# A change to a kernel

A Trainium2 kernel in raw Bass. Each change is traced through the code before it is run; then its result is given, and at the end why.

## The inputs

From the reference program:

~~~python
kernel_name = 'mk_seq_preln_d1_jaxref_r8_e7e0e7'
~~~

The reference program's inputs, by name, type and shape:

~~~text
L0_attn_x: float32 [8, 512, 128]
L0_attn_Wq: float32 [128, 1024]
L0_attn_bq: float32 [1024]
L0_attn_Wkv: float32 [128, 2048]
L0_attn_bkv: float32 [2048]
L0_attn_Wo: float32 [1024, 128]
L0_attn_bo: float32 [128]
L0_ffn_w1s: float32 [128, 512]
L0_ffn_w2s: float32 [128, 512]
L0_ffn_w3s: float32 [512, 128]
L0_ffn_W1: float32 [8, 128, 512]
L0_ffn_W2: float32 [8, 128, 512]
L0_ffn_W3: float32 [8, 512, 128]
L0_ffn_Wg: float32 [128, 8]
~~~

## The kernel

This version passes the check below. Parts that the changes do not touch are left out, as marked.

~~~python
from contextlib import ExitStack
import concourse.bass as bass
from concourse import mybir
F32 = mybir.dt.float32
F32R = mybir.dt.float32r
BF16 = mybir.dt.bfloat16
F16 = mybir.dt.float16
U32 = mybir.dt.uint32
I32 = mybir.dt.int32
ALU = mybir.AluOpType
ACT = mybir.ActivationFunctionType
AX_X = mybir.AxisListType.X
P = 128
BATCH, SEQ, EMB = 8, 512, 128
HEADS, DHEAD = 16, 64
HALF = DHEAD // 2
GROUP = P // HALF
GROUPS = HEADS // GROUP
QT = SEQ // P
UNITS = [[(0, 0), (1, 0), (1, 1)], [(2, k) for k in range(3)], [(3, k) for k in range(4)]]
NU = len(UNITS)
STEPS = GROUP * NU
BSTEPS = GROUPS * STEPS
GW = GROUP * DHEAD
TILES = BATCH * QT
EPS = 1e-5
EXPERTS, INTER = 8, 512
TOKENS = BATCH * SEQ
ROW = EMB + 1
NOBODY = TOKENS
RTILES = TILES + EXPERTS - 1
SLOTS = RTILES * P
CHUNK = INTER // P
RING = 8
AHEAD = 2
# ... lines 36 to 41 stand in the diff
def chunks_of(hg, last=False):
    kinds = [OT0, OT1, WO]
    kinds += [] if last and hg == GROUPS - 1 else [QB, V01, V23]
    kinds += [] if last and hg >= GROUPS - 2 else [KA, KB, QA]
    kinds += {1: [BACK, LN2] if last else [BACK, LN2, LNT], 2: [LG]}.get(hg, [])
    return sorted(kinds, key=lambda k: (SLOT_OF[k], -k))
def chunks_before(hg, kind, last=False):
    return sum(len(chunks_of(i, last)) for i in range(hg)) + chunks_of(hg, last).index(kind)
CHUNKS_PER_BATCH = sum(len(chunks_of(i)) for i in range(GROUPS))
assert CHUNKS_PER_BATCH % 2 == 0
def chunk_at(b, hg, kind, last=False):
# ... lines 53 to 59 left out
def attention(nc, ctx, x, wqk, wv, wo, bqk, bv, bo, tables, x_res, xn2, logits, xt2_all, zeros_to, consts):
    def sb(name, shape, dt):
        return ctx.enter_context(nc.sbuf_tensor(name, shape, dt))
    def sem(name):
        return ctx.enter_context(nc.semaphore(name))
    NG = GROUPS
    wqk_hi = sb("wqk_hi", [P, NG, 4, P], F16)
    wqk_lo = sb("wqk_lo", [P, NG, 4, P], F16)
    wv_hi = sb("wv_hi", [P, NG, GW], F16)
    wv_lo = sb("wv_lo", [P, NG, GW], F16)
    wo_hi = sb("wo_hi", [P, 2 * NG, EMB], F16)
    wo_lo = sb("wo_lo", [P, 2 * NG, EMB], F16)
    wo_raw = xn2[:, :, :].rearrange("p t r -> p (t r)")[:, 0:2 * NG * EMB].rearrange("p (g m) -> p g m", m=EMB)
    rope = sb("rope", [P, 2, 2, 2, SEQ], F32)
    bqk_s = sb("bqk_s", [P, NG, 4], F32)
# ... lines 75 to 82 stand in the diff
    stats = sb("stats", [P, QT, 6], F32)
    mv = sb("mv", [P, QT, 2], F32)
    veps = sb("veps", [P, QT], F32)
    mhalf = sb("mhalf", [P, QT], F32)
    wait_pad = sb("wait_pad", [P, 1], F32)
    rstd = sb("rstd", [P, QT], F32)
    xn = sb("xn", [P, QT, EMB], F32)
# ... lines 90 to 92 left out
    rstd2 = sb("rstd2", [P, QT], F32)
    xn2_t = sb("xn2_t", [P, QT, EMB], F32)
    xt2 = sb("xt2", [P, SEQ], F32)
    wg_s = sb("wg_s", [P, EXPERTS], F32)
    xt_hi = sb("xt_hi", [P, 2, SEQ], F16)
    xt_lo = sb("xt_lo", [P, 2, SEQ], F16)
    k_half = sb("k_half", [P, 2, SEQ], F32)
# ... lines 100 to 115 stand in the diff
    w_down, wo_down = (down[:, i:i + 1].bitcast(F32) for i in range(2))
    w_pieces = ((wqk_hi, wqk_lo, 0, 1), (wv_hi, wv_lo, 0, 1), (wqk_hi, wqk_lo, 1, 2), (wqk_hi, wqk_lo, 2, NG), (wv_hi, wv_lo, 1, NG))
    def w_piece(k):
        hi, lo, g0, g1 = w_pieces[k]
        first, wide = (0, 4 * P) if hi is wqk_hi else (NG * 4 * P, GW)
# ... lines 121 to 126 stand in the diff
    negmax = sb("negmax", [P, 2, QT, GROUP], F32)
    rowsum = sb("rowsum", [P, 2, QT, GROUP], F32)
    recip = sb("recip", [P, QT, GROUP], F32)
    o_sb = sb("o_sb", [P, QT, GW], F32)
    ot_hi = sb("ot_hi", [P, 2, QT, P], F16)
    ot_lo = sb("ot_lo", [P, 2, QT, P], F16)
    with ExitStack() as pctx:
        ps_s = pctx.enter_context(nc.psum_tensor("ps_s", [P, 2, 512], F32))
        ps_pt = pctx.enter_context(nc.psum_tensor("ps_pt", [P, 2, 512], F32))
        ps_o = pctx.enter_context(nc.psum_tensor("ps_o", [P, 2, 2, GW], F32))
        ps_m = pctx.enter_context(nc.psum_tensor("ps_m", [P, 2, 512], F32))
        in_qkv = sem("in_qkv")
        in_rope = sem("in_rope")
        in_w = sem("in_w")
# ... lines 141 to 146 left out
        wsplit = sem("wsplit")
# ... lines 148 to 166 left out
        rhi = sem("rhi")
        rlo = sem("rlo")
        stacked = [sem(f"stacked{h}") for h in range(GROUP)]
        wsum = sem("wsum")
        wnorm = sem("wnorm")
        scaling = sem("scaling")
        scaled = sem("scaled")
        wosum = sem("wosum")
# ... lines 175 to 181 stand in the diff
        maxed = sem("maxed")
        expd = sem("expd")
        turned = sem("turned")
        pthi = sem("pthi")
        ptlo = sem("ptlo")
        pvd = sem("pvd")
# ... lines 188 to 197 left out
        def tiles_of(u):
            blocks = UNITS[u]
            return [(i, slice(P * min(n for n, b in enumerate(blocks) if b[0] == i),
                              P * (1 + max(n for n, b in enumerate(blocks) if b[0] == i))))
                    for i in sorted({b[0] for b in blocks})]
        def place(j):
            return j % NU, (j % STEPS) // NU, (j // STEPS) % 2
        @block.sync
        def _(sp):
            xr = x.rearrange("b (t p) e -> p (b t) e", p=P)
            sp.dma_start(x_res[:, QT:2 * QT, :], xr[:, 0:QT, :]).then_inc(in_x0, 16)
            sp.dma_start(w_raw[:, 0:4 * NG * P], wqk).then_inc(in_qkv, 16)
            sp.dma_start(w_raw[:, 4 * NG * P:4 * NG * P + NG * GW], wv).then_inc(in_qkv, 16)
            sp.dma_start(ident[:, :], tables["ident"]).then_inc(in_qkv, 16)
# ... lines 212 to 218 stand in the diff
            for name in next_consts:
                sp.dma_start(consts[name][:, :], tables[name]).then_inc(in_next, 16)
            sp.dma_start(x_res[:, 2 * QT:, :], xr[:, QT:, :]).then_inc(in_x, 16)
            def stack_head(G, h):
                used = STEPS * (G - 1) + NU * (h + 1)
                if not isinstance(G, int):
                    used = sp.snap(used)
                if h == 0:
                    sp.wait_ge(rlo, 2 * G + 2)
# ... lines 228 to 237 stand in the diff
            def save_xn2(b):
                dst = xn2[:, bass.ds(b * QT, QT), 0:EMB] if isinstance(b, int) else xn2_slot(b)
                x_off = b * (P * SEQ) if isinstance(b, int) else sp.snap(b * (P * SEQ))
                sp.wait_ge(ln2, 13 * b + 13)
                sp.dma_start(dst, xn2_t[:, :, :]).then_inc(xn2_saved, 16)
                x_dst = bass.AP(tensor=xt2_all.tensor, offset=x_off, ap=[[SEQ, P], [1, SEQ]])
# ... lines 244 to 248 left out
            def batch(b, last):
                for hg in range(NG - 1 if last else NG):
                    for h in range(GROUP):
# ... lines 252 to 256 left out
            for h in range(GROUP):
# ... lines 258 to 267 left out
        def _(pool):
            nc.gpsimd.memset(mhalf[:, :], -0.5).then_inc(const, 1)
            nc.gpsimd.memset(ones_f[:, :], 1.0).then_inc(const, 1)
# ... lines 271 to 277 left out
            def rstd_of(b):
                if 0 < b:
                    pool.wait_ge(ln, 13 * b + 8)
                    nc.gpsimd.tensor_scalar(veps[:, :], mv[:, :, 1], EPS, X_UP ** -2, ALU.add, ALU.mult).then_inc(ln, 1)
                pool.wait_ge(ln, 13 * b + 9)
                nc.gpsimd.tensor_tensor(rstd[:, :], veps[:, :], mhalf[:, :], ALU.pow).then_inc(ln_rstd, 1)
            def rstd2_of(b):
                if b < BATCH:
                    pool.wait_ge(ln2, 13 * b + 8)
                    nc.gpsimd.tensor_scalar(veps2[:, :], mv2[:, :, 1], EPS, 1.0, ALU.add, ALU.mult).then_inc(ln2, 1)
                pool.wait_ge(ln2, 13 * b + 9)
                nc.gpsimd.tensor_tensor(rstd2[:, :], veps2[:, :], mhalf[:, :], ALU.pow).then_inc(ln2_rstd, 1)
            def normalised(out, slot, mv, rstd, ln, ln_rstd, n):
# ... lines 291 to 295 left out
                nc.gpsimd.tensor_tensor(out[:, :, :], out[:, :, :], by_row(rstd[:, :]), ALU.mult).then_inc(ln, 2)
# ... lines 297 to 305 left out
            def k_products(G):
                for ab in range(2):
                    pool.wait_ge(kbd, 2 * G + ab + 1)
                    nc.gpsimd.tensor_tensor(prod[:, 0, ab, :, :], k_half[:, ab:ab + 1, :].broadcast_to([P, 2, SEQ]),
                                            rope[:, 0, ab, :, :], ALU.mult).then_inc(kmul, 1)
            def q_first(G):
                pool.wait_ge(qad, G - 1)
                pool.wait_ge(radd, 2 * G)
                nc.gpsimd.tensor_tensor(prod[:, 1, 0, :, :], qa_half[:, :].unsqueeze(1).broadcast_to([P, 2, SEQ]),
                                        rope[:, 1, 0, :, :], ALU.mult).then_inc(qam, 1)
            def rotate(G, kq):
                if kq:
                    pool.wait_ge(qam, G)
                pool.wait_ge(qmul if kq else kmul, G + 3 if kq else 2 * G + 2)
                pool.wait_ge(rlo, 2 * (G - 1) + kq + 1)
                nc.gpsimd.tensor_tensor(rot[:, kq, :, :], prod[:, kq, 0, :, :], prod[:, kq, 1, :, :],
                                        ALU.add).then_inc(radd, 1)
# ... lines 323 to 340 stand in the diff
                high(G, 1)
                q_low(G)
                if norm is not None:
                    norm_rows(norm)
                if next_k:
                    q_first(G + 1)
# ... lines 347 to 350 left out
                    rotate(G + 1, 0)
                    high(G + 1, 0)
                    k_low(G + 1)
            def batch(b, last):
                for hg in range(NG):
                    if not (last and hg == NG - 1):
# ... lines 357 to 363 stand in the diff
            high(1, 0)
            k_low(1)
            for b in range(BATCH):
                batch(b, b == BATCH - 1)
            rstd2_of(BATCH)
        @block.scalar
        def _(act):
# ... lines 371 to 377 stand in the diff
            def xt_high(b, at):
                m, bank = at
                act.wait_ge(chunk, m + 1)
                nc.scalar.copy(xt_hi[:, b % 2, :], ps_m[:, bank, :]).then_inc(xt_h, 1)
            def xt2_copy(b, at):
                m, bank = at
                act.wait_ge(chunk, m + 1)
                act.wait_ge(xt2_saved, 16 * b + 16)
                nc.scalar.copy(xt2[:, :], ps_m[:, bank, :]).then_inc(xt2d, 1)
            def high(G, kq):
                act.wait_ge(radd, 2 * G + kq + 1)
                nc.scalar.copy(halves[G % 2][:, :, kq, :], rot[:, kq, :, :]).then_inc(rhi, 1)
            def k_bias(G, ab, hg, at, first):
                m, bank = at
                act.wait_ge(chunk, m + 1)
                if not first:
                    act.wait_ge(kmul, 2 * (G - 1) + ab + 1)
                nc.scalar.activation(k_half[:, ab, :], ps_m[:, bank, :], ACT.Identity, bias=bqk_s[:, hg, ab:ab + 1]).then_inc(kbd, 1)
            def q_bias(G, hg, at):
# ... lines 397 to 399 left out
                nc.scalar.activation(qa_half[:, :], ps_m[:, bank, :], ACT.Identity, bias=bqk_s[:, hg, QA:QA + 1]).then_inc(qad, 1)
            def v_first(G, c, par, at, first):
                m, bank = at
                act.wait_ge(chunk, m + 1)
                if not first:
                    act.wait_ge(pvd, STEPS * (G - 1) + 3)
                nc.scalar.activation(v_parts[:, par, 0, 2 * c:2 * c + 2, :].rearrange("p t d -> p (t d)"), ps_m[:, bank, :],
                                     ACT.Copy, scale=V_DOWN).then_inc(v1, 1)
            def exp(n, j):
                u, h, par = place(j)
# ... lines 410 to 416 stand in the diff
                u = j % NU
                act.wait_ge(turned, n + 4)
                act.wait_ge(pvd, n + 1)
                nc.scalar.copy(pt_hi[u][:, :, :].rearrange("p k q -> p (k q)"),
                               ps_pt[:, j % 2, 0:len(UNITS[u]) * P]).then_inc(pthi, 1)
            def ot_copy(c, at):
                m, bank = at
                act.wait_ge(chunk, m + 1)
                nc.scalar.copy(ot_hi[:, :, 2 * c:2 * c + 2, :].rearrange("p f t q -> p f (t q)"),
                               ps_m[:, bank, :].rearrange("p (f q) -> p f q", f=2)).then_inc(otd, 1)
# ... lines 427 to 447 left out
                                k_bias(G + 1, kind, (hg + 2) % NG, chunk_at(b, hg, kind, last), False)
                        if hg == 1 and t == SLOT_OF[LN2]:
                            xt2_copy(b, chunk_at(b, hg, LN2, last))
                        if hg == 1 and not last and t == SLOT_OF[LNT]:
                            xt_high(b + 1, chunk_at(b, hg, LNT, last))
            xt_high(0, first_chunk(0))
# ... lines 454 to 468 stand in the diff
            for ab in range(2):
                k_bias(1, ab, 1, first_chunk(8 + ab), False)
            high(0, 1)
            for k in range(3, len(w_pieces)):
                w_high(k)
            act.wait_ge(woscaled, 1)
            nc.scalar.activation(wo_hi[:, :, :], wo_raw, ACT.Copy, scale=wo_up).then_inc(woh, 1)
# ... lines 476 to 484 left out
        def _(dve):
# ... lines 486 to 499 left out
            def ln_veps(n, mv, veps, ln, shrink):
                dve.wait_ge(ln, 13 * n + 8)
                nc.vector.tensor_scalar(veps[:, :], mv[:, :, 1], EPS, shrink, ALU.add, ALU.mult).then_inc(ln, 1)
            def ln_apply(slot, n, out, mv, rstd, ln, ln_rstd):
                dve.wait_ge(ln_rstd, n + 1)
                xs = x_res[:, bass.ds(slot * QT, QT), :]
                for t in range(QT):
                    nc.vector.tensor_scalar(out[:, t, :], xs[:, t, :], mv[:, t, 0:1], rstd[:, t:t + 1],
                                            ALU.subtract, ALU.mult).then_inc(ln, 1)
            def take_logits(b, at):
                m, bank = at
                dve.wait_ge(chunk, m + 1)
                nc.vector.tensor_copy(logits[:, bass.ds(b * QT, QT), :].rearrange("p t e -> p (t e)"),
                                      ps_m[:, bank, 0:QT * EXPERTS]).then_inc(lgd, 1)
            def xt_low(b, bank):
                dve.wait_ge(xt_h, b + 1)
                nc.vector.tensor_tensor(xt_lo[:, b % 2, :], ps_m[:, bank, :], xt_hi[:, b % 2, :], ALU.subtract).then_inc(xt_l, 1)
            def q_products(G, ab, hg, at, first):
                m, bank = at
                dve.wait_ge(chunk, m + 1)
                if not first:
                    dve.wait_ge(radd, 2 * G)
                nc.vector.scalar_tensor_tensor(
# ... lines 523 to 535 stand in the diff
                    if i:
                        dve.wait_ge(ready, min(i, 4))
                    kinds = {} if then is None else {"op1": then}
                    nc.vector.tensor_scalar(out, src, x, y, op, **kinds).then_inc(ready, 1)
                dve.wait_ge(ready, 6)
                nc.vector.tensor_scalar(down[:, k:k + 1], n[4], 23, None, ALU.logical_shift_left).then_inc(ready, 1)
                nc.vector.tensor_scalar(up[:, k:k + 1], n[5], 23, None, ALU.logical_shift_left).then_inc(ready, 1)
                dve.wait_ge(ready, 8)
            def w_low(k):
                hi, lo, raw = w_piece(k)
                dve.wait_ge(wsplit_hi, k + 1)
                nc.vector.scalar_tensor_tensor(out=lo, in0=raw, scalar=w_up, in1=hi, op0=ALU.mult, op1=ALU.subtract).then_inc(wsplit, 1)
            def v_low(G, c, par, bank):
                dve.wait_ge(v1, 2 * G + c + 1)
                vp = v_parts[:, par, :, 2 * c:2 * c + 2, :].rearrange("p k t d -> p k (t d)")
                nc.vector.scalar_tensor_tensor(out=vp[:, 1, :], in0=ps_m[:, bank, :], scalar=V_DOWN, in1=vp[:, 0, :],
                                               op0=ALU.mult, op1=ALU.subtract).then_inc(v2, 1)
# ... lines 553 to 560 stand in the diff
                dve.wait_ge(pthi, n + 1)
                nc.vector.tensor_tensor(pt_lo[u][:, :, :].rearrange("p k q -> p (k q)"), ps_pt[:, j % 2, 0:len(UNITS[u]) * P],
                                        pt_hi[u][:, :, :].rearrange("p k q -> p (k q)"), ALU.subtract).then_inc(ptlo, 1)
            def reciprocals(g, par):
                dve.wait_ge(expd, STEPS * g + STEPS + 3)
                nc.vector.reciprocal(recip[:, :, :], rowsum[:, par, :, :]).then_inc(rec, 1)
                dve.wait_ge(rec, g + 1)
            def normalise(g, c):
                dve.wait_ge(pvd, STEPS * g + (STEPS - NU + 1 if c == 0 else STEPS) + 3)
                nc.vector.tensor_tensor(
                    o_sb[:, 2 * c:2 * c + 2, :].rearrange("p t (h d) -> p (t h) d", d=DHEAD),
                    ps_o[:, c, :, :].rearrange("p t (h d) -> p (t h) d", d=DHEAD),
                    recip[:, 2 * c:2 * c + 2, :].rearrange("p t h -> p (t h)").unsqueeze(2).broadcast_to([P, 2 * GROUP, DHEAD]),
                    ALU.mult).then_inc(normed, 1)
            def ot_low(G, c, at):
# ... lines 576 to 578 left out
                nc.vector.tensor_tensor(ot_lo[:, :, 2 * c:2 * c + 2, :].rearrange("p f t q -> p f (t q)"),
                                        ps_m[:, bank, :].rearrange("p (f q) -> p f q", f=2), hi, ALU.subtract).then_inc(otl, 1)
            def accumulate(hg, ordinal, at):
                m, bank = at
                dve.wait_ge(chunk, m + 1)
                if hg == 0:
                    nc.vector.tensor_scalar(acc[:, :], ps_m[:, bank, :], bias_col[:, :], None, ALU.add).then_inc(added, 1)
                else:
                    dve.wait_ge(added, ordinal + 1)
                    nc.vector.tensor_tensor(acc[:, :], ps_m[:, bank, :], acc[:, :], ALU.add).then_inc(added, 1)
            def residual(slot, at):
# ... lines 590 to 592 left out
                nc.vector.scalar_tensor_tensor(out=xs, in0=ps_m[:, bank, :], scalar=o_down[:, :], in1=xs, op0=ALU.mult,
                                               op1=ALU.add).then_inc(resd, 1)
# ... lines 595 to 628 left out
                        if hg == 2 and t == SLOT_OF[LG]:
                            take_logits(b, chunk_at(b, hg, LG, last))
                        if hg == 0 and t == 3 and not last:
                            ln_stats(b + 2, b + 1, stats, mv, ln)
                        if hg == 1 and not last and t == SLOT_OF[LNT]:
                            xt_low(b + 1, chunk_at(b, hg, LNT, last)[1])
            dve.wait_ge(in_x0, 16)
# ... lines 636 to 653 stand in the diff
            for c in range(2):
                v_low(0, c, 0, first_chunk(5 + c)[1])
            for kq in range(2):
                dve.wait_ge(qmul if kq else kmul, 2)
                nc.vector.tensor_tensor(rot[:, kq, :, :], prod[:, kq, 0, :, :], prod[:, kq, 1, :, :], ALU.add).then_inc(radd, 1)
# ... lines 659 to 670 stand in the diff
            dve.wait_ge(bsum, 1)
            nc.vector.scalar_tensor_tensor(out=bias_col[:, :], in0=ps_s[:, 0, 0:1], scalar=bo_s[:, :], in1=o_up[:, :],
                                           op0=ALU.add, op1=ALU.mult).then_inc(biased, 1)
            dve.wait_ge(woh, 1)
            nc.vector.scalar_tensor_tensor(out=wo_lo[:, :, :], in0=wo_raw, scalar=wo_up, in1=wo_hi[:, :, :],
                                           op0=ALU.mult, op1=ALU.subtract).then_inc(wol, 1)
            for n in range(3):
# ... lines 678 to 694 left out
        def _(pe):
# ... lines 696 to 730 left out
            def project_qk(kind, hg, bank, x):
                split3(ps_m[:, bank, :], wqk_hi[:, hg, kind, :], wqk_lo[:, hg, kind, :], xt_hi[:, x, :], xt_lo[:, x, :]).then_inc(chunk, 1)
            def project_v(c, hg, bank, x):
                for u in range(2):
                    t = 2 * c + u
                    last = split3(ps_m[:, bank, u * GW:(u + 1) * GW], xt_hi[:, x, t * P:(t + 1) * P], xt_lo[:, x, t * P:(t + 1) * P],
# ... lines 737 to 744 left out
            def turn_x(b, xn, ln, bank):
                pe.wait_ge(ln, 13 * b + 13)
                for t in range(QT):
                    last = nc.tensor.transpose(ps_m[:, bank, t * P:(t + 1) * P], xn[:, t, :], ident[:, :])
                last.then_inc(chunk, 1)
            def router(b, bank):
                pe.wait_ge(xt2d, b + 1)
                for t in range(QT):
                    last = nc.tensor.matmul(ps_m[:, bank, t * EXPERTS:(t + 1) * EXPERTS], xt2[:, t * P:(t + 1) * P], wg_s[:, :],
                                            start=True, stop=True)
                last.then_inc(chunk, 1)
            def turn_o(c, n_norm, bank):
                pe.wait_ge(normed, n_norm)
                for u in range(2):
                    for f in range(2):
                        k = 2 * f + u
                        last = nc.tensor.transpose(ps_m[:, bank, k * P:(k + 1) * P], o_sb[:, 2 * c + u, f * P:(f + 1) * P], ident[:, :])
                last.then_inc(chunk, 1)
            def out_project(hg, f, bank):
                w = 2 * hg + f
                return split3(ps_m[:, bank, :], wo_hi[:, w, :], wo_lo[:, w, :], ot_hi[:, f, :, :].rearrange("p t q -> p (t q)"),
                              ot_lo[:, f, :, :].rearrange("p t q -> p (t q)"), start=(f == 0), stop=(f == 1))
            def turn_back(bank):
                for t in range(QT):
                    last = nc.tensor.transpose(ps_m[:, bank, t * P:(t + 1) * P], acc[:, t * P:(t + 1) * P], ident[:, :])
                last.then_inc(chunk, 1)
            def scores(n, j, g):
# ... lines 772 to 787 stand in the diff
                pe.wait_ge(expd, n + 4)
                pe.wait_ge(ptlo, n + 1)
                for k in range(len(UNITS[u])):
                    last = nc.tensor.transpose(ps_pt[:, j % 2, k * P:(k + 1) * P], probs[u][:, k * P:(k + 1) * P], ident[:, :])
                last.then_inc(turned, 1)
            def values(n, j, g):
                u, h, par = place(j)
# ... lines 795 to 799 left out
                for blk, (i, k) in enumerate(UNITS[u]):
                    out = ps_o[:, i // 2, i % 2, h * DHEAD:(h + 1) * DHEAD]
                    for pt, parts in ((pt_hi[u], (0, 1)), (pt_lo[u], (0,))):
                        for v in parts:
                            last = nc.tensor.matmul(out, pt[:, blk, :], v_parts[:, par, v, k, h * DHEAD:(h + 1) * DHEAD],
# ... lines 805 to 841 left out
                                issue(kind, g, hg, b, chunk_at(b, hg, kind, last)[1])
                        if t == SLOT_OF[WO] - 1:
                            bank_read(WO, g, hg, b, last)
                            pe.wait_ge(otl, 2 * g + 2)
                            out_project((hg + NG - 1) % NG, 0, wo_bank)
                        values(n, j, g)
# ... lines 848 to 855 stand in the diff
            for m, (kind, hg, read, value) in enumerate((
                    (KB, 0, xt_l, 1), (QA, 0, kbd, 1), (QB, 0, kbd, 2), (V01, 0, qmul, 1),
                    (V23, 0, qmul, 2), (QA, 1, v2, 1), (KA, 1, v2, 2), (KB, 1, qmul, 3))):
                if kind == V01:
                    pe.wait_ge(wsplit, 2)
                if kind == QA and hg == 1:
# ... lines 862 to 868 stand in the diff
            pe.wait_ge(wosum, 1)
            nc.tensor.matmul(ps_s[:, 1, 0:1], ones_f[:, :], w_sum[:, 1:2], start=True, stop=True).then_inc(wonorm, 1)
            pe.wait_ge(wsplit, len(w_pieces))
            pe.wait_ge(biased, 1)
            pe.wait_ge(wol, 1)
            for n in range(3):
# ... lines 875 to 891 left out
def mixture(nc, ctx, x_res, xn2, logits, xt2_all, routed, base, w_shared, w_experts, consts, out):
    def sb(name, shape, dt):
        return ctx.enter_context(nc.sbuf_tensor(name, shape, dt))
    def sem(name):
        return ctx.enter_context(nc.semaphore(name))
    E, T = EXPERTS, TILES
    WALL = 3 * INTER
    PIECE = INTER // 2
    ws_hi = sb("ws_hi", [P, WALL], F32R)
    ws_lo = sb("ws_lo", [P, WALL], F32R)
    w_raw = sb("w_raw", [P, 2, WALL], F32)
    we = sb("we", [P, 2, E, WALL], F32R)
    we_hi, we_lo = we[:, 0, :, :], we[:, 1, :, :]
    ident, tri, ones, rev, tile_no, token_no = (consts[n] for n in ("ident", "tri", "ones_b", "rev", "tile_no", "token_no"))
# ... lines 906 to 920 left out
    xt_raw = sb("xt_raw", [P, 2, SEQ], F32)
    xt_hi = sb("fxt_hi", [P, 2, SEQ], F32R)
    xt_lo = sb("fxt_lo", [P, 2, SEQ], F32R)
# ... lines 924 to 938 left out
    in_w = [sem(f"fin_w{i}") for i in range(2)]
# ... lines 940 to 984 left out
    def _(sp):
        for v in range(2):
# ... lines 987 to 989 left out
            sp.dma_start(w_raw[:, v, :], w_experts[v]).then_inc(in_w[v], 16)
# ... lines 991 to 994 left out
        def pair(k, last):
            for v in range(2):
                b = 2 * k + v
                if not last:
                    e_off = (b + 2) * (P * WALL)
                    x_off = (b + 3) * (P * SEQ)
                    sp.wait_ge(sxl, b + 1)
                    sp.dma_start(xt_raw[:, v, :], bass.AP(tensor=xt2_all.tensor, offset=x_off, ap=[[SEQ, P], [1, SEQ]])
                                 ).then_inc(in_x[v], 16)
                    sp.wait_ge(wlo, b + 1)
                    sp.dma_start(w_raw[:, v, :], bass.AP(tensor=w_experts.tensor, offset=e_off, ap=[[WALL, P], [1, WALL]])
                                 ).then_inc(in_w[v], 16)
            for v in range(2):
                b = 2 * k + v
                dst, src = base[bass.ds(b * SEQ, SEQ), :], x_res[:, bass.ds((b + 1) * QT, QT), :]
                dst = dst.rearrange("(t p) e -> p t e", p=P)
# ... lines 1011 to 1013 left out
                sp.dma_start(dst, src).then_inc(based, 16)
# ... lines 1015 to 1031 left out
    def _(pool):
        nc.gpsimd.memset(yt[:, 1, :], 0.0).then_inc(zero, 1)
        pool.wait_ge(slotted, 2)
        for b in range(BATCH):
# ... lines 1036 to 1040 left out
            for first in range(0, WALL, PIECE):
                part = slice(first, first + PIECE)
                ins = nc.gpsimd.tensor_tensor(we_lo[:, b, part], w_raw[:, b % 2, part], we_hi[:, b, part].bitcast(F32), ALU.subtract)
# ... lines 1044 to 1072 left out
    def _(act):
# ... lines 1074 to 1087 left out
        def w_high(k, v):
            act.wait_ge(in_w[v], 16 * k + 16)
            e = 2 * k + v
            nc.scalar.copy(we_hi[:, bass.ds(e, 1), :].rearrange("p o w -> p (o w)"), w_raw[:, v, :]).then_inc(whi, 1)
# ... lines 1092 to 1142 left out
    def _(dve):
# ... lines 1144 to 1161 left out
        link(V.tensor_reduce(top[:, :], lg, AX_X, ALU.max))
        link(V.tensor_tensor(hit[:, :, :], lg, by_t(top), ALU.is_equal))
        link(V.tensor_tensor(hit[:, :, :], hit[:, :, :], by_e(rev), ALU.mult))
        link(V.tensor_reduce(top[:, :], hit[:, :, :], AX_X, ALU.max))
# ... lines 1166 to 1175 left out
        src, d = 0, 1
        while d < T:
            V.tensor_copy(cum[1 - src][:, :, 0:d], cum[src][:, :, 0:d])
            link(V.tensor_tensor(cum[1 - src][:, :, d:], cum[src][:, :, d:], cum[src][:, :, 0:T - d], ALU.add))
            src, d = 1 - src, 2 * d
        link(V.tensor_tensor(excl[:, :, :], counts, cum[src][:, :, :], ALU.subtract))
        link(V.tensor_scalar(count_i[:, :], cum[src][:, :, T - 1], float(P - 1), None, ALU.add))
# ... lines 1183 to 1185 left out
        while d < E:
            V.tensor_copy(ends[1 - esrc][:, 0:d], ends[esrc][:, 0:d])
            link(V.tensor_tensor(ends[1 - esrc][:, d:], ends[esrc][:, d:], ends[esrc][:, 0:E - d], ALU.add))
# ... lines 1189 to 1191 left out
        link(V.scalar_tensor_tensor(out=hit[:, :, :], in0=by_e(starts), scalar=float(P), in1=hit[:, :, :],
                                    op0=ALU.mult, op1=ALU.add))
        link(V.tensor_tensor(hit[:, :, :], hit[:, :, :], hot[:, :, :], ALU.mult))
        link(V.tensor_reduce(slot_f[:, :], hit[:, :, :], AX_X, ALU.add))
# ... lines 1196 to 1199 left out
        link(V.tensor_reduce(owner_f[:, :], past[:, :, :], AX_X, ALU.add))
        V.tensor_scalar(owner[:, :], owner_f[:, :], float(E - 1), None, ALU.min).then_inc(owned, 1)
        def multiply(s, p):
            dve.wait_ge(sg, s + 1)
            V.tensor_tensor(hid[:, p, :], ps_h[:, p, 1, :], gate[:, p, :], ALU.mult).then_inc(shm, 1)
# ... lines 1205 to 1207 left out
        def add_shared(b):
            dve.wait_ge(syt, b + 3)
            xs = x_res[:, bass.ds((b + 1) * QT, QT), :].rearrange("p t e -> p (t e)")
            V.tensor_tensor(xs, ps_t[:, :], xs, ALU.add).then_inc(sr, 1)
# ... lines 1212 to 1234 left out
        def row_multiply(j, v):
            dve.wait_ge(rg, j + 1)
            V.tensor_tensor(hid[:, v % 2, :], ps_h[:, v % 2, 1, :], gate[:, v % 2, :], ALU.mult).then_inc(rhm, 1)
# ... lines 1238 to 1240 left out
        def add_rows(j, k, v):
            dve.wait_ge(ry, j + 1)
            dve.wait_ge(gin[v], 16 * k + 16)
            V.tensor_tensor(res[:, v, :], ps_y[:, v % 2, 0:EMB], res[:, v, :], ALU.add).then_inc(rp, 1)
            dve.wait_ge(rp, j + 1)
            V.tensor_tensor(res[:, v, :], ps_y[:, v % 2, EMB:2 * EMB], res[:, v, :], ALU.add).then_inc(ra, 1)
# ... lines 1247 to 1264 left out
    def _(pe):
        pe.sem_inc(syc, 2)
        pe.sem_inc(syt, 1)
        def split3(o, a_hi, a_lo, b_hi, b_lo, start, stop, skip=False):
            nc.tensor.matmul(o, a_hi, b_hi, start=start, stop=False, skip_group_check=skip)
            nc.tensor.matmul(o, a_hi, b_lo, start=False, stop=False, skip_group_check=skip)
            return nc.tensor.matmul(o, a_lo, b_hi, start=False, stop=stop, skip_group_check=skip)
# ... lines 1272 to 1275 left out
        def hidden(s, v, c):
            pe.wait_ge(shm, s + 1)
            for w in range(2):
                cols = slice(w * INTER + c * P, w * INTER + (c + 1) * P)
                last = split3(ps_h[:, c % 2, w, :], ws_hi[:, cols], ws_lo[:, cols], xt_hi[:, v, :], xt_lo[:, v, :], True, True)
# ... lines 1281 to 1288 left out
        def turn_y(b, v):
            pe.wait_ge(sye, b + 3)
            pe.wait_ge(sr, b + 2)
            for i in range(QT):
                last = nc.tensor.transpose(ps_t[:, i * P:(i + 1) * P], yt[:, v, i * P:(i + 1) * P], ident[:, :])
# ... lines 1294 to 1321 left out
        def turn_rows(j, k, v):
            pe.wait_ge(rin[v % RING], 16 * k + 16)
            pe.wait_ge(rxl, j + 1)
            nc.tensor.transpose(ps_x[:, 0:P], rows[:, v % RING, 0:EMB], ident[:, :]).then_inc(rxt, 1)
# ... lines 1326 to 1332 left out
        def turn_hidden(j, v):
            pe.wait_ge(rhm, j + 3)
            pe.wait_ge(rhl, j + 1)
            for c in range(CHUNK):
                last = nc.tensor.transpose(ps_t[:, c * P:(c + 1) * P], hid[:, v % 2, c * P:(c + 1) * P], ident[:, :])
            last.then_inc(rht, 1)
        def row_project(j, v, e):
            pe.wait_ge(rhl, j + 2)
            pe.wait_ge(ra, j + 1)
            for c in range(CHUNK):
                cols = slice(c * P, (c + 1) * P)
                w3 = slice(2 * INTER + c * EMB, 2 * INTER + (c + 1) * EMB)
                both = we[:, :, bass.ds(e, 1), w3].rearrange("p s o w -> p s (o w)")
                nc.tensor.matmul(ps_y[:, v % 2, 0:2 * EMB].rearrange("p (s w) -> p s w", s=2), ht_hi[:, v % 2, cols], both,
                                 start=(c == 0), stop=False)
                last = nc.tensor.matmul(ps_y[:, v % 2, 0:EMB], ht_lo[:, v % 2, cols],
# ... lines 1349 to 1375 left out
def build(nc, t, out):
# ... lines 1377 to 1379 left out
    xt2_all = dram("xt2_all", [BATCH + 1, P, SEQ])
    with ExitStack() as ctx:
        sb = lambda name, shape, dt: ctx.enter_context(nc.sbuf_tensor(name, shape, dt))
# ... lines 1383 to 1385 left out
        consts = {"ident": sb("ident", [P, P], F32), "tri": sb("tri", [P, P], BF16), "ones_b": sb("ones_b", [P, P], BF16),
                  "rev": sb("rev", [P, EXPERTS], F32),
                  "tile_no": sb("tile_no", [P, RTILES], F32), "token_no": sb("token_no", [P, TILES], U32)}
        with ExitStack() as actx:
            attention(nc, actx, t["x_in"], t["wqk"], t["wv"], t["wo"], t["bqk"], t["bv"], t["bo"], t, x_res, xn2, logits,
# ... lines 1391 to 1394 left out
def kernel(**inputs):
    import numpy as np
# ... lines 1397 to 1399 left out
    a = {k: np.ascontiguousarray(v) for k, v in inputs.items()}
    D, H = DHEAD, HEADS
    def halves(w):
        w = w.reshape(w.shape[0], GROUPS, GROUP, 2, HALF)
        return w.transpose(0, 1, 3, 2, 4).reshape(w.shape[0], GROUPS, 2, P)
    wq, wkv = a["L0_attn_Wq"], a["L0_attn_Wkv"]
    wqk = np.concatenate([halves(wkv[:, :H * D]), halves(wq)], axis=2).reshape(P, -1)
    bqk = np.concatenate([halves(a["L0_attn_bkv"][None, :H * D]), halves(a["L0_attn_bq"][None])], axis=2)
    inv = (np.float32(1.0) / np.float32(10000.0) ** (np.arange(0, D, 2, dtype=np.float32) / np.float32(D))).astype(np.float32)
# ... lines 1409 to 1423 stand in the diff
        w3 = np.moveaxis(w3.reshape(*lead, CHUNK, P, EMB), -3, -2).reshape(*lead, P, CHUNK * EMB)
        return np.concatenate([w1, w2, w3], axis=-1)
    arrays.update({
        "wg": a["L0_ffn_Wg"], "w_shared": expert(a["L0_ffn_w1s"], a["L0_ffn_w2s"], a["L0_ffn_w3s"]),
        "w_experts": expert(a["L0_ffn_W1"], a["L0_ffn_W2"], a["L0_ffn_W3"]),
        "tri": (q < k).astype(ml_dtypes.bfloat16), "ones_b": np.ones((P, P), ml_dtypes.bfloat16),
        "rev": np.tile(np.arange(EXPERTS, 0, -1, dtype=np.float32), (P, 1)),
        "tile_no": np.tile(np.arange(RTILES, dtype=np.float32), (P, 1)),
        "token_no": (np.arange(TILES)[None, :] * P + np.arange(P)[:, None]).astype(np.uint32),
    })
    arrays = {k: np.ascontiguousarray(v) for k, v in arrays.items()}
    nc = _bacc.Bacc("TRN2", target_bir_lowering=False, num_devices=1)
    t = {k: nc.dram_tensor(k + "_dram", v.shape, _mybir.dt.from_np(v.dtype), kind="ExternalInput").ap() for k, v in arrays.items()}
# ... lines 1437 to 1440 left out
~~~

## The check

Each version is built for the chip and then run in the instruction-level simulator with its race detector on. The run must end, and the outputs must be finite and agree with the reference within bounds. A version can fail by a data race, a semaphore race, a deadlock, NaN or inf, wrong values, a read of memory that it has not written, or a refusal by the build. The simulator fills memory that was never written with NaN and refuses most reads of bytes that still belong to an earlier tile. The race detector takes semaphore waits and drains, with what follows from them, as order. Queue order serves between TensorE's matmuls and transposes, except in the row-tile case below; on another engine it does not order a compute instruction's write after an earlier compute instruction's read, whatever the distance. It also counts as data races, when nothing orders them, two engines on one PSUM bank and 32-partition quadrant, reads included; two matmuls from different row tiles of one tiling mode into one bank and quadrant; and two Pool instructions in which different Q7 cores both read or both write the same 16 partitions, the cores being counted from each operand's start partition. A wait on an engine's compute instruction covers its earlier compute instructions. Most reads of SBUF or PSUM bytes last written under another tensor's name are refused, padding included.

## Change 1, to the kernel above

~~~diff
--- before.py
+++ after.py
@@ -36,6 +36,8 @@
 NEG = -1e30
 X_UP = 2.0 ** 12
 V_DOWN = 2.0 ** -16
+ROPE_DOWN = 2.0 ** -16
+SCORE_UP = DHEAD ** 0.5 * (X_UP * ROPE_DOWN) ** 2
 KA, KB, QA, QB, OT0, OT1, V01, V23, WO, BACK, LNT, LN2, LG = range(13)
 SLOT_OF = {QB: 0, OT0: 1, OT1: 2, BACK: 3, LNT: 7, QA: 4, KA: 5, KB: 6, WO: 8, V01: 9, V23: 10, LN2: 11, LG: 11}
 FIRST_CHUNKS = 10
@@ -75,8 +77,7 @@
     bv_s = sb("bv_s", [P, 2 * NG], F32)
     bo_s = sb("bo_s", [P, 1], F32)
     ident = consts["ident"]
-    ident_b = sb("ident_b", [P, P], BF16)
-    causal = sb("causal", [P, P], BF16)
+    causal = sb("causal", [P, SEQ], BF16)
     zero_row = sb("zero_row", [P, ROW], F32)
     bias_col = sb("bias_col", [P, 1], F32)
     acc = sb("acc", [P, SEQ], F32)
@@ -100,16 +101,16 @@
     qa_half = sb("qa_half", [P, SEQ], F32)
     prod = sb("prod", [P, 2, 2, 2, SEQ], F32)
     rot = sb("rot", [P, 2, 2, SEQ], F32)
-    halves = [sb(f"halves{i}", [P, 2, 4, SEQ], F32R) for i in range(2)]
-    stack = [sb(f"stack{h}", [P, 3, SEQ], F32R) for h in range(GROUP)]
+    halves = [sb(f"halves{i}", [P, 2, 4, SEQ], F16) for i in range(2)]
+    stack = [sb(f"stack{h}", [P, 3, SEQ], F16) for h in range(GROUP)]
     v_parts = sb("v_parts", [P, 2, 2, QT, GW], F16)
-    w_raw = halves[1][:, :, :, :].rearrange("p a k s -> p (a k s)").bitcast(F32)[:, 0:NG * (4 * P + GW)]
-    w_sum = sb("w_sum", [P, 2], F32)
+    w_raw = sb("aw_raw", [P, NG * (4 * P + GW)], F32)[:, :]
+    w_sum = sb("w_sum", [P, 3], F32)
     ones_f = sb("ones_f", [P, P], F32)
     expo = sb("expo", [P, 2, 6], I32)
     up = sb("up", [P, 2], I32)
     down = sb("down", [P, 2], I32)
-    rope_down = sb("rope_down", [P, 1], F32)
+    exp_down = sb("exp_down", [P, 1], F32)
     o_up = sb("o_up", [P, 1], F32)
     o_down = sb("o_down", [P, 1], F32)
     w_up, wo_up = (up[:, i:i + 1].bitcast(F32) for i in range(2))
@@ -121,6 +122,7 @@
         flat = (lambda t: t[:, g0:g1, :, :].rearrange("p g k m -> p (g k m)")) if hi is wqk_hi else (
             lambda t: t[:, g0:g1, :].rearrange("p g m -> p (g m)"))
         return flat(hi), flat(lo), w_raw[:, first + g0 * wide:first + g1 * wide]
+    masked = [sb(f"masked{u}", [P, len(UNITS[u]) * P], F32) for u in range(NU)]
     probs = [sb(f"probs{u}", [P, len(UNITS[u]) * P], F32) for u in range(NU)]
     pt_hi = [sb(f"pt_hi{u}", [P, len(UNITS[u]), P], F16) for u in range(NU)]
     pt_lo = [sb(f"pt_lo{u}", [P, len(UNITS[u]), P], F16) for u in range(NU)]
@@ -175,7 +177,6 @@
         wonorm = sem("wonorm")
         woscaling = sem("woscaling")
         woscaled = sem("woscaled")
-        roped = sem("roped")
         v1 = sem("v1")
         v2 = sem("v2")
         scored = sem("scored")
@@ -212,7 +213,7 @@
             sp.dma_start(bqk_s[:, :, :], bqk).then_inc(in_qkv, 16)
             sp.dma_start(rope[:, :, :, :, :], tables["rope"]).then_inc(in_rope, 16)
             for dst, src in ((wo_raw.rearrange("p g m -> p (g m)"), wo), (bv_s[:, :], bv),
-                             (bo_s[:, :], bo.rearrange("(e o) -> e o", o=1)), (ident_b[:, :], tables["ident_b"]),
+                             (bo_s[:, :], bo.rearrange("(e o) -> e o", o=1)),
                              (causal[:, :], tables["causal"]), (wg_s[:, :], tables["wg"])):
                 sp.dma_start(dst, src).then_inc(in_w, 16)
             next_consts = [name for name in consts if name != "ident"]
@@ -228,10 +229,10 @@
                 if not isinstance(G, int) or G > 0:
                     sp.wait_ge(scored, used)
                 for ab in range(2):
-                    src = halves[G % 2][HALF * h:HALF * (h + 1), ab, :, :].bitcast(F32)
-                    dst = stack[h][HALF * ab:HALF * (ab + 1), :, :].bitcast(F32)
+                    src = halves[G % 2][HALF * h:HALF * (h + 1), ab, :, :]
+                    dst = stack[h][HALF * ab:HALF * (ab + 1), :, :]
                     sp.dma_start(dst, src[:, 0:3, :]).then_inc(stacked[h], 16)
-                    low = stack[h][2 * HALF + HALF * ab:2 * HALF + HALF * (ab + 1), :, :].bitcast(F32)
+                    low = stack[h][2 * HALF + HALF * ab:2 * HALF + HALF * (ab + 1), :, :]
                     back = bass.AP(tensor=src.tensor, offset=src.offset + 3 * SEQ,
                                    ap=[list(src.ap[0]), [-SEQ, 3], [1, SEQ]])
                     sp.dma_start(low, back).then_inc(stacked[h], 16)
@@ -323,18 +324,18 @@
             def high(G, kq):
                 pool.wait_ge(radd, 2 * G + kq + 1)
                 if G == 1:
-                    pool.wait_ge(wsplit, len(w_pieces))
+                    pool.wait_ge(rlo, 2)
                 if G > 1:
                     for h in range(GROUP):
                         pool.wait_ge(stacked[h], 64 * (G - 1))
                 nc.gpsimd.tensor_copy(halves[G % 2][:, :, kq, :], rot[:, kq, :, :]).then_inc(rhi, 1)
             def k_low(G):
                 pool.wait_ge(rhi, 2 * G + 1)
-                nc.gpsimd.tensor_tensor(halves[G % 2][:, :, 3, :], rot[:, 0, :, :], halves[G % 2][:, :, 0, :].bitcast(F32),
+                nc.gpsimd.tensor_tensor(halves[G % 2][:, :, 3, :], rot[:, 0, :, :], halves[G % 2][:, :, 0, :],
                                         ALU.subtract).then_inc(rlo, 1)
             def q_low(G):
                 pool.wait_ge(rhi, 2 * G + 2)
-                nc.gpsimd.tensor_tensor(halves[G % 2][:, :, 2, :], rot[:, 1, :, :], halves[G % 2][:, :, 1, :].bitcast(F32),
+                nc.gpsimd.tensor_tensor(halves[G % 2][:, :, 2, :], rot[:, 1, :, :], halves[G % 2][:, :, 1, :],
                                         ALU.subtract).then_inc(rlo, 1)
             def group_work(G, norm=None, norm2=None, next_k=True):
                 rotate(G, 1)
@@ -357,7 +358,7 @@
                         group_work(NG * b + hg + 1, b + 1 if hg == 0 and not last else None,
                                    b if hg == 1 else None, not (last and hg == NG - 2))
             rstd_of(0)
-            pool.wait_ge(roped, 2)
+            pool.wait_ge(in_rope, 16)
             k_products(0)
             k_products(1)
             rotate(1, 0)
@@ -371,7 +372,9 @@
             act.sem_inc(expd, 3)
             act.wait_ge(in_qkv, 64)
             squares = rot[:, :, :, :].rearrange("p k h s -> p (k h s)").bitcast(BF16)
-            nc.scalar.activation(squares[:, 0:NG * (4 * P + GW)], w_raw, ACT.Square, accum_out=w_sum[:, 0:1]).then_inc(wsum, 1)
+            nc.scalar.activation(squares[:, 0:4 * NG], bqk_s[:, :, :].rearrange("p g k -> p (g k)"), ACT.Square,
+                                 accum_out=w_sum[:, 2:3]).then_inc(wsum, 1)
+            nc.scalar.activation(squares[:, 4 * NG:4 * NG + NG * (4 * P + GW)], w_raw, ACT.Square, accum_out=w_sum[:, 0:1]).then_inc(wsum, 1)
             def w_high(k):
                 hi, _, raw = w_piece(k)
                 nc.scalar.activation(hi, raw, ACT.Copy, scale=w_up).then_inc(wsplit_hi, 1)
@@ -410,7 +413,8 @@
                 act.wait_ge(maxed, n + 1)
                 act.wait_ge(turned, n + 1)
                 for i, cols in tiles_of(u):
-                    last = nc.scalar.activation(probs[u][:, cols], ps_s[:, j % 2, cols], ACT.Exp, bias=negmax[:, par, i, h:h + 1],
+                    last = nc.scalar.activation(probs[u][:, cols], masked[u][:, cols], ACT.Exp, bias=negmax[:, par, i, h:h + 1],
+                                                scale=-1.0,
                                                 accum_out=rowsum[:, par, i, h:h + 1])
                 last.then_inc(expd, 1)
             def pt_high(n, j):
@@ -454,15 +458,13 @@
             act.wait_ge(scaled, 1)
             for k in range(2):
                 w_high(k)
-            act.wait_ge(in_rope, 16)
-            nc.scalar.activation(rope[:, 0, :, :, :], rope[:, 0, :, :, :], ACT.Copy, scale=rope_down[:, :]).then_inc(roped, 1)
             act.wait_ge(scaled, 2)
             for ab in range(2):
                 k_bias(0, ab, 0, first_chunk(1 + ab), True)
             w_high(2)
             for c in range(2):
                 v_first(0, c, 0, first_chunk(5 + c), True)
-            act.wait_ge(in_w, 96)
+            act.wait_ge(in_w, 80)
             nc.scalar.activation(probs[2][:, :].bitcast(BF16).rearrange("p (g m) -> p g m", m=EMB), wo_raw, ACT.Square,
                                  accum_out=w_sum[:, 1:2]).then_inc(wosum, 1)
             high(0, 0)
@@ -523,13 +525,13 @@
                     out=prod[:, 1, ab, :, :], in0=ps_m[:, bank, :].rearrange("p (o s) -> p o s", o=1).broadcast_to([P, 2, SEQ]),
                     scalar=bqk_s[:, hg, QA + ab:QA + ab + 1], in1=rope[:, 1, ab, :, :],
                     op0=ALU.add, op1=ALU.mult).then_inc(qmul, 1)
-            def scales(k, norm, done, ready):
+            def scales(k, norm, done, ready, least):
                 dve.wait_ge(done, 1)
                 n = [expo[:, k, i:i + 1] for i in range(6)]
                 steps = ((n[0], norm.bitcast(I32), 23, None, ALU.arith_shift_right, None),
                          (n[1], n[0], 1, None, ALU.add, None),
                          (n[2], n[1], 1, None, ALU.arith_shift_right, None),
-                         (n[3], n[2], 13, -1, ALU.max, ALU.mult),
+                         (n[3], n[2], least, -1, ALU.max, ALU.mult),
                          (n[4], n[3], -1, 49, ALU.mult, ALU.add),
                          (n[5], n[3], 205, None, ALU.add, None))
                 for i, (out, src, x, y, op, then) in enumerate(steps):
@@ -553,8 +555,11 @@
             def rowmax(n, j):
                 u, h, par = place(j)
                 dve.wait_ge(scored, n + 1)
+                dve.wait_ge(expd, n + 1)
                 for i, cols in tiles_of(u):
-                    last = nc.vector.tensor_reduce(negmax[:, par, i, h:h + 1], ps_s[:, j % 2, cols], AX_X, ALU.max, negate=True)
+                    last = nc.vector.tensor_tensor_reduce(
+                        out=masked[u][:, cols], in0=ps_s[:, j % 2, cols], in1=causal[:, SEQ - P * (i + 1):], scale=exp_down[:, :],
+                        scalar=3.0e38, op0=ALU.add, op1=ALU.min, accum_out=negmax[:, par, i, h:h + 1])
                 last.then_inc(maxed, 1)
             def pt_low(n, j):
                 u = j % NU
@@ -636,18 +641,15 @@
             ln_stats(1, 0, stats, mv, ln)
             ln_veps(0, mv, veps, ln, X_UP ** -2)
             ln_apply(1, 0, xn, mv, rstd, ln, ln_rstd)
-            scales(0, ps_m[:, 1, 0:1], wnorm, scaling)
-            nc.vector.tensor_scalar(rope_down[:, :], w_down, 1.0 / X_UP, None, ALU.mult).then_inc(scaled, 1)
+            scales(0, ps_m[:, 1, 0:1], wnorm, scaling, 40)
+            nc.vector.tensor_scalar(exp_down[:, :], w_down, w_down, -1.0 / SCORE_UP, ALU.mult, ALU.mult).then_inc(scaled, 1)
             w_low(0)
             xt_low(0, 0)
             bqk_flat = bqk_s[:, :, :].rearrange("p g k -> p (g k)")
             nc.vector.tensor_scalar(bqk_flat, bqk_flat, w_up, X_UP, ALU.mult, ALU.mult).then_inc(scaled, 1)
             w_low(1)
             dve.wait_ge(in_rope, 16)
-            dve.wait_ge(scaled, 1)
-            rope_q = rope[:, 1, :, :, :].rearrange("p a h s -> p (a h s)")
-            nc.vector.tensor_scalar(rope_q, rope_q, rope_down[:, :], None, ALU.mult).then_inc(roped, 1)
-            dve.wait_ge(roped, 2)
+            dve.wait_ge(scaled, 2)
             for ab in range(2):
                 q_products(0, ab, 0, first_chunk(3 + ab), True)
             w_low(2)
@@ -659,12 +661,12 @@
             q_products(1, 0, 1, first_chunk(7), False)
             for kq in range(2):
                 dve.wait_ge(rhi, kq + 1)
-                nc.vector.tensor_tensor(halves[0][:, :, 2 if kq else 3, :], rot[:, kq, :, :], halves[0][:, :, kq, :].bitcast(F32),
+                nc.vector.tensor_tensor(halves[0][:, :, 2 if kq else 3, :], rot[:, kq, :, :], halves[0][:, :, kq, :],
                                         ALU.subtract).then_inc(rlo, 1)
-            dve.wait_ge(in_w, 96)
+            dve.wait_ge(in_w, 80)
             for k in range(3, len(w_pieces)):
                 w_low(k)
-            scales(1, ps_s[:, 1, 0:1], wonorm, woscaling)
+            scales(1, ps_s[:, 1, 0:1], wonorm, woscaling, 13)
             nc.vector.tensor_scalar(o_up[:, :], w_up, wo_up, X_UP * V_DOWN, ALU.mult, ALU.mult).then_inc(woscaled, 1)
             nc.vector.tensor_scalar(o_down[:, :], w_down, wo_down, 1.0 / (X_UP * V_DOWN), ALU.mult, ALU.mult).then_inc(woscaled, 1)
             dve.wait_ge(woscaled, 2)
@@ -772,16 +774,14 @@
                 u, h, _ = place(j)
                 if u == 0:
                     pe.wait_ge(stacked[h], 64 * (g + 1))
-                pe.wait_ge(expd, n + 2)
+                if n >= 2:
+                    pe.wait_ge(maxed, n - 1)
                 st = stack[h]
                 for i, cols in tiles_of(u):
                     q0, w = i * P, (i + 1) * P
                     for part in (1, 2):
-                        nc.tensor.matmul(ps_s[:, j % 2, cols], st[:, part, q0:q0 + P], st[:, 0, 0:w], start=(cols.start == 0 and part == 1),
-                                         stop=False, skip_group_check=True)
-                for i, cols in tiles_of(u):
-                    last = nc.tensor.matmul(ps_s[:, j % 2, cols][:, i * P:(i + 1) * P], ident_b[:, :], causal[:, :], start=False,
-                                            stop=True, skip_group_check=True)
+                        last = nc.tensor.matmul(ps_s[:, j % 2, cols], st[:, part, q0:q0 + P], st[:, 0, 0:w],
+                                                start=(part == 1), stop=(part == 2))
                 last.then_inc(scored, 1)
             def turn_p(n, j):
                 u = j % NU
@@ -848,8 +848,9 @@
             pe.wait_ge(const, 7)
             pe.wait_ge(in_qkv, 64)
             turn_x(0, xn, ln, 0)
-            pe.wait_ge(wsum, 1)
-            nc.tensor.matmul(ps_m[:, 1, 0:1], ones_f[:, :], w_sum[:, 0:1], start=True, stop=True).then_inc(wnorm, 1)
+            pe.wait_ge(wsum, 2)
+            nc.tensor.matmul(ps_m[:, 1, 0:1], ones_f[:, :], w_sum[:, 2:3], start=True, stop=False)
+            nc.tensor.matmul(ps_m[:, 1, 0:1], ones_f[:, :], w_sum[:, 0:1], start=False, stop=True).then_inc(wnorm, 1)
             pe.wait_ge(wsplit, 1)
             pe.wait_ge(xt_l, 1)
             project(KA, 0, 1)
@@ -862,7 +863,7 @@
                     pe.wait_ge(wsplit, 3)
                 pe.wait_ge(read, value)
                 project(kind, hg, m % 2)
-            pe.wait_ge(in_w, 96)
+            pe.wait_ge(in_w, 80)
             for k in range(2 * NG):
                 last = nc.tensor.matmul(ps_s[:, 0, 0:1], wo_raw[:, k, :], bv_s[:, k:k + 1], start=(k == 0), stop=(k == 2 * NG - 1))
             last.then_inc(bsum, 1)
@@ -1409,15 +1410,15 @@
     ang = np.arange(SEQ, dtype=np.float32)[:, None] * inv[None, :]
     cos, sin = (np.tile(f(ang).astype(np.float32).T, (GROUP, 1)) for f in (np.cos, np.sin))
     rope = np.stack([np.stack([np.stack([cos, sin], 1), np.stack([-sin, cos], 1)], 1) * s
-                     for s in (np.float32(1.0), np.float32(D ** -0.5))], 1).astype(np.float32)
+                     for s in (np.float32(ROPE_DOWN), np.float32(ROPE_DOWN))], 1).astype(np.float32)
     import ml_dtypes
     q, k = np.arange(P)[:, None], np.arange(P)[None, :]
     arrays = {
         "x_in": a["L0_attn_x"], "wqk": wqk, "wv": wkv[:, H * D:],
         "wo": a["L0_attn_Wo"].reshape(2 * GROUPS, P, EMB).transpose(1, 0, 2).reshape(P, -1),
         "bqk": bqk[0].transpose(2, 0, 1), "bv": a["L0_attn_bkv"][H * D:].reshape(2 * GROUPS, P).T, "bo": a["L0_attn_bo"],
-        "rope": rope, "ident": np.eye(P, dtype=np.float32), "ident_b": np.eye(P).astype(ml_dtypes.bfloat16),
-        "causal": np.where(k > q, NEG, 0.0).astype(ml_dtypes.bfloat16),
+        "rope": rope, "ident": np.eye(P, dtype=np.float32),
+        "causal": np.concatenate([np.zeros((P, SEQ - P)), np.where(k > q, NEG, 0.0)], 1).astype(ml_dtypes.bfloat16),
     }
     def expert(w1, w2, w3):
         lead = w1.shape[:-2]
~~~

### Trace

1. Hunks in order.
- Constants `ROPE_DOWN = 2^-16`, `SCORE_UP = 8*(2^12*2^-16)^2 = 2^-5`.
- `ident_b` goes; `causal` widens to [P,512] bf16.
- `halves`, `stack` become F16; `w_raw` becomes its own tensor `aw_raw`; `w_sum` has 3 columns; `exp_down` replaces `rope_down`.
- `masked[u]` added; semaphore `roped` removed; one `in_w` DMA dropped, waits 96 to 80.
- sp: bitcasts dropped in `stack_head`.
- Pool: `high(1)` waits `rlo` 2; bitcasts dropped; `roped` becomes `in_rope`.
- ACT: extra Square on `bqk_s`; Exp reads `masked` with scale -1; rope scaling removed.
- DVE: `scales` takes `least`; `rowmax` is `tensor_tensor_reduce`; rope scaling removed.
- PE: `scores` waits `maxed`, mask matmul gone; norm takes two matmuls.
- Host: rope scaled, causal padded with zeros.

2. Space. GROUP = 4, GROUPS = 4, GW = 256. Bytes per partition: `ident_b` -256, `causal` +768, `halves` -16384, `stack` -12288, `aw_raw` 3072*4 = +12288, `masked` 10*512 = +5120, `w_sum` +4. The total shrinks by 10748, so space closes.

3. Norm. `squares` views `rot` as 2048*4/2 = 4096 bf16; 16 + 3072 = 3088 columns fit, and the two writes are disjoint. `bqk_s` is covered by `act.wait_ge(in_qkv, 64)` (wqk, wv, ident, bqk). PE waits `wsum` 2, then starts on column 2 and accumulates column 0. The later in-place scaling of `bqk_s` by DVE follows `wnorm`, which follows `wsum`, so the new ACT read is ordered. `rot` is later written by DVE after `kmul`, itself after ACT's `kbd`, so that also closes.

4. Does F16 overflow? With m = max(half exponent, 40), up = 2^(78-m) and down = 2^(m-78). The Frobenius norm times up stays below 2^15; a normalised row times 2^12 has norm at most about 2^15.5. A product is below 2^30.5, with the bias now inside the norm adding at most 2^27. Times 2^-16 gives about 2^14.6, and rotation by at most sqrt 2 about 2^15.1, below 65504. The floor 40 keeps `w_down`^2 at 2^-76, a normal number. High plus low F16 parts leave enough precision.

5. Score scale and sign. PSUM holds q·k*(X_UP*w_up*ROPE_DOWN)^2. `exp_down` is -w_down^2/SCORE_UP, so multiplication gives -(q·k)/8. The min is minus the row maximum; Exp of -masked + negmax is exp(score - max). A masked entry becomes about +1e30*32*w_down^2, hugely positive, so min ignores it and Exp gives 0. This takes the instruction as (in0+in1)*scale followed by a min from 3e38; the Trainium skill does not describe that instruction, nor whether its scale may be a `[P,1]` pointer. Operands otherwise suit VectorE: one PSUM input, SBUF bf16 in1, SBUF fp32 outputs, all from partition 0.

6. Widths. Unit 0: tile 0 has cols 0:128 and `causal[:, 384:]`; tile 1 has 128:384 and `causal[:, 256:]`, 256 wide. Unit 1: i=2, 384 wide. Unit 2: i=3, 512 wide. The last 128 columns are the diagonal mask in each, matching k > q.

7. PSUM flags. In unit 0, the start of tile 1 clears bits over the bank, but tile 0 has already stopped and the PSUM page says data stays. Nothing accumulates there again. The three-part products still work: part 1 gives Khi·Qhi + Klo·Qlo, part 2 the crossed terms.

8. `masked` reuse. `expd` starts at 3, so exp(n-3) brings it to n+1; `dve.wait_ge(expd, n + 1)` holds the rewrite of `masked[n%3]`. At n=0 and n=2 it passes at once; n=3 needs 4, which is exp(0). Exp waits `maxed` n+1 before reading.

9. `ps_s` reuse. scores(2) waits `maxed` 1, which is rowmax(0), the only reader of bank 0 now. scores(3) waits 2. n=0,1 carry no wait; the prologue use of both banks ends through `biased` and `wol`, which PE waits first. The new waits are weaker than the old `expd` ones, so no cycle is added. Does the weaker order free something else? `turn_p` retains `expd` n+4, `stack_head` retains `scored`, `reciprocals` retains `expd`. `negmax` has two group parities and closes.

10. Could `if n >= 2` meet a runtime n? `scores(n, j, g)` separates n from j, and `stack_head` guards with `isinstance(G, int)`, so n may be an expression in the loop. The callers and loop are in lines left out. This stays open.

11. `high(1)` with `rlo` 2. DVE alone makes the first two `rlo` increments, so Pool's `k_low(1)` increment comes after them, and `rhi` from `high(1,0)` follows ACT's two. DVE needs ACT's `high(0,·)` and its own `rot`; ACT needs `kmul` and `kbd` work that Pool did earlier. No cycle. `halves[1]` no longer aliases the raw weights, so the old `wsplit` order is not needed.

12. Rope and scaling order. Pool and DVE both wait `in_rope` 16, and nobody rewrites `rope`. DVE waits `scaled` 2 before reading `bqk_s`; `exp_down`, the first `scaled` increment, is covered too. `scales` ends with `ready` 8, so `w_down` is visible before `exp_down` reads it.

13. `in_w` has five DMAs: wo, bv, bo, causal, wg, or 80. ACT, DVE and PE printed waits are all 80. DVE's wait precedes the first `rowmax`, so `causal` is loaded.

14. DMA. `src` and `dst` are both F16, so sp performs no cast, which the DMA page would forbid on HWDGE. `src.offset + 3*SEQ` counts F16 elements of the same tensor, and rows 3, 2, 1 stay in [4, 512]. Pool's F32 minus F16 into F16 touches its own partitions only.

15. Weighing. No fault was found in order, range or scale. The riskiest new access is DVE's rewrite of `masked[u]` against ACT's Exp, closed by `dve.wait_ge(expd, n + 1)`. The remaining doubt is a build refusal, over the pointer `scale` or the comparison on n. The forecast is a pass.

Verdict before the run: it passes the check (chance of passing: 72 in 100).

### Result

The version passed the check. It also gave the right result on a Trainium2 chip.

## Why change 1 passed

A near version failed with a semaphore race:

~~~text
SemaphoreRace: Pool (I-807) increments semaphore 129:rhi from 2 to 3 and is not ordered after DVE (I-5033)'s wait for it >= 2, which can be met by Activation (I-1895) (incremented it to 2) and also by this update: on hardware the wait may pass after either.
~~~

From that version to this one:

~~~diff
--- before.py
+++ after.py
@@ -324,4 +324,6 @@
             def high(G, kq):
                 pool.wait_ge(radd, 2 * G + kq + 1)
+                if G == 1:
+                    pool.wait_ge(rlo, 2)
                 if G > 1:
                     for h in range(GROUP):
~~~

The tightest place is `rhi` at the prologue's end. ACT's `high(0, 0)` and `high(0, 1)` raise it to 1 and 2; Pool's `high(1, 0)` raises it again; DVE waits `dve.wait_ge(rhi, kq + 1)`, so for 1 and then 2.

Pool's own earlier waits do not order it after the second DVE wait, nor after ACT's second increment, which the wait counts. `radd` 3 needs DVE's two `rot` adds and Pool's own `rotate(1, 0)`, and `rotate` waits only for `rlo` 1, which follows DVE's wait for 1.

The old kernel had `pool.wait_ge(wsplit, len(w_pieces))`. Its last `w_low` comes after both `rhi` waits on DVE, so besides guarding the raw weights inside `halves[1]` it also ordered `rhi`. Moving those weights to `aw_raw` removes the first need only.

Here `pool.wait_ge(rlo, 2)` takes over. The second `rlo` increment is DVE's subtraction after its wait for `rhi` 2, and no Pool `rlo` increment can precede `high(1, 0)`. The near version lacks just these two lines, and its message names that case: Pool's increment from 2 to 3 is not ordered after DVE's wait for 2, which Activation's increment could also meet. The rule comes from the message. This version also gave the right result on the chip.

The trace in hindsight. The forecast was right. Step 11 decided it: it takes DVE's two `rlo` increments and concludes that "`rhi` from `high(1,0)` follows ACT's two", which is the risk the near version shows.

Step 11 has a false statement. It says "ACT needs `kmul` and `kbd` work that Pool did earlier"; Pool does only the `kmul` part, while `kbd` is incremented by ACT's own `k_bias`. The absence of a cycle stands.

Step 5 guessed how the reduce instruction uses a `[P,1]` pointer `scale`, and step 10 rested on left-out callers for `if n >= 2`. The pass settles both for this version.

To carry over. When a buffer is un-aliased and the wait that guarded it is dropped or replaced, list every semaphore that the old wait also ordered, above all one incremented by two engines while a third waits for an intermediate value.
